# A change to a kernel

A Trainium2 kernel in Tile. Each change is traced through the code before it is run; then its result is given, and at the end why.

## The inputs

From the reference program:

~~~python
kernel_name = 'mk_seq_preln_d2_jaxref_r4_1acac3'
~~~

The reference program's inputs, by name, type and shape:

~~~text
L0_attn_x: float32 [4, 2048, 256]
L0_attn_ln1_w: float32 [256]
L0_attn_mu_r: float32 [256]
L0_attn_mu_k: float32 [256]
L0_attn_mu_v: float32 [256]
L0_attn_mu_w: float32 [256]
L0_attn_mu_g: float32 [256]
L0_attn_Wr: float32 [256, 256]
L0_attn_Wk: float32 [256, 256]
L0_attn_Wv: float32 [256, 256]
L0_attn_Wg: float32 [256, 256]
L0_attn_Wo: float32 [256, 256]
L0_attn_w0: float32 [256]
L0_attn_wA: float32 [256, 64]
L0_attn_wB: float32 [64, 256]
L0_attn_u: float32 [16, 16]
L0_attn_gn_w: float32 [16, 16]
L0_attn_gn_b: float32 [16, 16]
L0_attn_ln2_w: float32 [256]
L0_attn_ffn_w1: float32 [256, 1024]
L0_attn_ffn_w2: float32 [1024, 256]
L0_ffn_shared_up: float32 [2, 128, 256]
L0_ffn_shared_down: float32 [2, 256, 128]
L0_ffn_routed_up: float32 [16, 128, 256]
L0_ffn_routed_down: float32 [16, 256, 128]
L0_ffn_router_w: float32 [16, 256]
L1_attn_W_in: float32 [1024, 256]
L1_attn_W_conv: float32 [512, 1, 4]
L1_attn_b_conv: float32 [512]
L1_attn_W_x: float32 [32, 512]
L1_attn_W_dt: float32 [512, 512]
L1_attn_b_dt: float32 [512]
L1_attn_W_out: float32 [256, 512]
L1_attn_A_log: float32 [512, 16]
L1_attn_D: float32 [512]
L1_ffn_router_w0: float32 [256, 32]
L1_ffn_wg0: float32 [32, 256, 128]
L1_ffn_wu0: float32 [32, 256, 128]
L1_ffn_wd0: float32 [32, 128, 256]
L1_ffn_router_w1: float32 [256, 32]
L1_ffn_wg1: float32 [32, 256, 128]
L1_ffn_wu1: float32 [32, 256, 128]
L1_ffn_wd1: float32 [32, 128, 256]
~~~

## The kernel

This version passes the check below. Parts that the changes do not touch are left out, as marked.

~~~python
import numpy as np
import concourse.bacc as bacc
import concourse.bass as bass
import concourse.tile as tile
from concourse import mybir
from concourse._compat import with_exitstack
from concourse.bass_utils import run_bass_kernel_spmd
F32 = mybir.dt.float32
I32 = mybir.dt.int32
AF = mybir.ActivationFunctionType
ALU = mybir.AluOpType
AX = mybir.AxisListType
PSUM = bass.MemoryType.PSUM
DRAM = bass.MemoryType.DRAM
P = 128
D = 256
KC = D // P
TC = 512
S = TC // P
# ... lines 20 to 198 left out
class Common:
# ... lines 200 to 208 left out
        return self.c[:, col : col + P]
    def stats(self, pool, xt):
        nc = self.nc
        st = pool.tile([P, S, 6], F32, name="bn_st")
        mv = pool.tile([P, S, 2], F32, name="bn_mv")
        for s in range(S):
            nc.vector.bn_stats(st[:, s, :], xt[:, s, :])
            nc.vector.bn_aggr(mv[:, s, :], st[:, s, :])
        return mv
    def rsqrt(self, pool, v, which, name):
        r = pool.tile([P, S], F32, name=name)
        self.nc.scalar.activation(r, v, AF.Sqrt, bias=self.eps[:, which : which + 1])
        self.nc.vector.reciprocal(r, r)
        return r
    def normalize(self, out, xt, mv, rstd):
        for s in range(S):
            self.nc.vector.tensor_scalar(
                out[:, s, :], xt[:, s, :], mv[:, s, 0:1], rstd[:, s : s + 1],
                ALU.subtract, ALU.mult,
            )
    def to_features(self, psum, tok, put):
        for kc in range(KC):
            pt = psum.tile([P, TC], F32, tag="mm", name="pt")
            for s in range(S):
                self.nc.tensor.transpose(
                    pt[:, s * P : (s + 1) * P], tok[:, s, kc * P : (kc + 1) * P], self.ident
                )
            put(kc, pt)
class Plan:
    def __init__(self):
        self.steps = {}
    def at(self, step, fn, *args):
        self.steps.setdefault(step, []).append((fn, args))
    def run(self, tc):
        with tc.manual_schedule():
            for step in sorted(self.steps):
                for fn, args in self.steps[step]:
                    fn(*args)
def laying(plan, order, n, stage):
    places = sum(len(p) for p in order.values())
    seen = {}
    def lay(fn, *args):
        name = f"{stage}.{fn.__name__.strip('<>')}"
        i = seen[name] = seen.get(name, -1) + 1
        plan.at(n * places + order[name][i], fn, *args)
    return lay
class Banks:
    def __init__(self, ctx, tc, name, n):
        self.free = [
            ctx.enter_context(tc.tile_pool(name=f"{name}{i}", bufs=1, space=PSUM))
            for i in range(n)
        ]
        self.held = {}
    def take(self, shape, name):
        pool = self.free.pop(0)
        t = pool.tile(shape, F32, tag="bank", name=name)
        self.held[id(t)] = (t, pool)
        return t
    def give(self, t):
        self.free.append(self.held.pop(id(t))[1])
@with_exitstack
def rwkv_phase(ctx, tc, cm, nb, nt, x_in, x_out, w, beside):
    nc = tc.nc
    wp = ctx.enter_context(tc.tile_pool(name="a_w", bufs=1))
    p1 = ctx.enter_context(tc.tile_pool(name="a_1", bufs=1))
    p2 = ctx.enter_context(tc.tile_pool(name="a_2", bufs=2))
    p3 = ctx.enter_context(tc.tile_pool(name="a_3", bufs=3))
    p4 = ctx.enter_context(tc.tile_pool(name="a_4", bufs=4))
    sm = ctx.enter_context(tc.tile_pool(name="a_s", bufs=4))
    psum = ctx.enter_context(tc.tile_pool(name="a_ps", bufs=4, space=PSUM))
    pone = ctx.enter_context(tc.tile_pool(name="a_p1", bufs=1, space=PSUM))
    pd = ctx.enter_context(tc.tile_pool(name="a_pd", bufs=2, space=PSUM))
    dram = ctx.enter_context(tc.tile_pool(name="a_dr", bufs=3, space=DRAM))
    NJ = HD // NC
    vec = wp.tile([P, V_END], F32, name="a_vec")
    nc.scalar.dma_start(vec, w["vec"])
    sq = {}
    for n in ("Wr", "Wk", "Wv", "Wg", "Wo"):
        sq[n] = wp.tile([P, KC, D], F32, name=f"a_{n}")
        nc.scalar.dma_start(sq[n], w[n].rearrange("(c p) n -> p c n", p=P))
# ... lines 289 to 296 stand in the diff
    nc.scalar.dma_start(w1, w["w1"].rearrange("(c p) n -> p c n", p=P))
    w2 = wp.tile([P, NFF // P, D], F32, name="a_w2")
    nc.scalar.dma_start(w2, w["w2"].rearrange("(c p) n -> p c n", p=P))
    few = wp.tile([P, 4], F32, name="a_few")
    for i, v in enumerate((EPS_LN, -0.5, -1.0, EPS_RMS)):
        nc.vector.memset(few[:, i : i + 1], v)
    last = wp.tile([P, nb, KC], F32, name="a_last")
    nc.vector.memset(last, 0.0)
    state = wp.tile([P, nb, KC, NJ, NC], F32, name="a_state")
    nc.vector.memset(state, 0.0)
    def col(v, kc):
        return vec[:, v + kc : v + kc + 1]
    def rows(ap):
        return ap.rearrange("(s p) d -> p s d", p=P)
    def each(i):
        return few[:, i : i + 1].to_broadcast([P, S])
    def small(out, a, b, op):
        nc.gpsimd.tensor_tensor(out, a, b, op)
    def transposes(x, kc):
        pt = psum.tile([P, TC], F32, tag="mm", name="pt")
        for s in range(S):
            nc.tensor.transpose(
                pt[:, s * P : (s + 1) * P], x[:, s, kc * P : (kc + 1) * P], cm.ident
            )
        return pt
    plan = Plan()
    def front(n, c):
        b, t = n % nb, n // nb
        def load():
            c["x"] = p1.tile([P, S, D], F32, name="a_x")
            nc.sync.dma_start(c["x"], rows(x_in(b, t)))
            c["st"] = sm.tile([P, S, 6], F32, name="bn_st")
            c["mv"] = sm.tile([P, S, 2], F32, name="bn_mv")
        def stats(s):
            nc.vector.bn_stats(c["st"][:, s, :], c["x"][:, s, :])
            nc.vector.bn_aggr(c["mv"][:, s, :], c["st"][:, s, :])
        def scales():
            mean, var = c["mv"][:, :, 0], c["mv"][:, :, 1]
            rs, r2, sh, s2 = (
                sm.tile([P, S], F32, name=f"a_{n}") for n in ("rs", "r2", "sh", "s2")
            )
            small(rs, var, each(0), ALU.add)
            small(rs, rs, each(1), ALU.pow)
            small(r2, rs, rs, ALU.mult)
            small(r2, r2, var, ALU.mult)
            small(r2, r2, each(3), ALU.add)
            small(r2, r2, each(1), ALU.pow)
            small(r2, r2, rs, ALU.mult)
            small(sh, mean, each(2), ALU.mult)
            small(s2, sh, r2, ALU.mult)
            small(sh, sh, rs, ALU.mult)
            c["rs"], c["sh"], c["r2"], c["s2"] = rs, sh, r2, s2
        def normal(s):
            if s == 0:
                c["hn"] = p1.tile([P, S, D], F32, tag="a_hn", name="a_hn")
            nc.scalar.activation(
                c["hn"][:, s, :], c["x"][:, s, :], AF.Identity,
                bias=c["s2"][:, s : s + 1], scale=c["r2"][:, s : s + 1],
            )
        def turn(kc):
            c["pt", kc] = transposes(c["hn"], kc)
        def turned(kc):
            if kc == 0:
                c["h"] = p1.tile([P, KC, TC + 1], F32, name="a_h")
                nc.scalar.copy(c["h"][:, :, 0], last[:, b, :])
            nc.scalar.activation(
                c["h"][:, kc, 1 : TC + 1], c["pt", kc], AF.Copy, scale=col(V_LN1, kc)
            )
            if kc == KC - 1:
                nc.scalar.copy(last[:, b, :], c["h"][:, :, TC])
        def differ():
            c["xx"] = p1.tile([P, KC, TC], F32, name="a_xx")
            nc.gpsimd.tensor_tensor(
                c["xx"], c["h"][:, :, 0:TC], c["h"][:, :, 1 : TC + 1], ALU.subtract
            )
        def scaled(i, pool, tag):
            c["m", i] = pool.tile([P, KC, TC], F32, tag=tag, name="a_mix")
            for kc in range(KC):
                nc.scalar.activation(
                    c["m", i][:, kc, :], c["xx"][:, kc, :], AF.Copy, scale=col(V_MU + KC * i, kc)
                )
        def mixed(i):
            nc.gpsimd.tensor_tensor(
                c["m", i], c["m", i], c["h"][:, :, 1 : TC + 1], ALU.add
            )
        def project(name, i, mc, pool=psum, tag="mm"):
            pp = pool.tile([P, TC], F32, tag=tag, name=f"p_{name}")
            for kc in range(KC):
                nc.tensor.matmul(
                    pp, sq[name][:, kc, mc * P : (mc + 1) * P], c["m", i][:, kc, :],
                    start=(kc == 0), stop=(kc == KC - 1),
                )
            c["p", name, mc] = pp
        def take(name, mc, func):
            if mc == 0:
                c[name] = p2.tile([P, KC, TC], F32, name=f"a_{name}")
            nc.scalar.activation(c[name][:, mc, :], c["p", f"W{name}", mc], func)
        def v_out(mc):
            if mc == 0:
                c["vd"] = dram.tile([D, TC], F32, name="a_vd")
            rows_of = c["vd"][mc * P : (mc + 1) * P, :].rearrange("(i q) t -> q i t", q=NC)
# ... lines 398 to 418 stand in the diff
            else:
                nc.scalar.activation(c["d", half], c["d", half], AF.Exp, scale=-1.0)
        lay = laying(plan, RWKV_ORDER, n, "front")
        lay(load)
        for s in range(S):
            lay(stats, s)
        lay(scales)
        for s in range(S):
            lay(normal, s)
        for kc in range(KC):
            lay(turn, kc)
            lay(turned, kc)
        lay(differ)
        pools = {2: (p2, "a_m"), 1: (p2, "a_m"), 3: (p2, "a_m"), 0: (p2, "a_mr"), 4: (p1, "a_mg")}
        for k, i in enumerate((2, 1, 3, 0, 4)):
            lay(scaled, i, *pools[i])
            lay(mixed, i)
        for mc in range(KC):
            lay(project, "Wv", 2, mc)
            lay(take, "v", mc, AF.Copy)
            lay(v_out, mc)
            lay(project, "Wk", 1, mc)
            lay(take, "k", mc, AF.Copy)
            lay(project, "Wg", 4, mc)
            lay(take, "g", mc, AF.Silu)
        lay(lora_in)
        lay(lora_act)
        for half in range(KC):
            lay(decay, half)
            lay(decayed, half, 0)
            lay(decayed, half, 1)
            lay(project, "Wr", 0, half, pone, "a_r")
    def back(n, c):
        b, t = n % nb, n // nb
        def v_in(half, js):
            vb = p4.tile([P, NC, TC], F32, name="a_vb")
            src = c["vd"][half * P + js * NC, :]
            ap = bass.AP(
                c["vd"].tensor, src.offset, [[0, HD], [HD * TC, P // HD], [1, NC * TC]]
            )
            nc.sync.dma_start(vb.rearrange("p n t -> p (n t)"), ap)
            c["vb", half, js] = vb
        def enter(half, js):
            vb = c["vb", half, js]
            nc.gpsimd.tensor_tensor(
                vb, vb, c["k"][:, half : half + 1, :].to_broadcast([P, NC, TC]), ALU.mult
            )
        def begin(half, js):
            c["sc", half, js] = p3.tile([P, NC, TC + 1], F32, name="a_sc")
            nc.scalar.copy(c["sc", half, js][:, :, 0], state[:, b, half, js, :])
        def scan(half, js, j):
            sc = c["sc", half, js]
            nc.vector.tensor_tensor_scan(
                sc[:, j, 1 : TC + 1], c["d", half], c["vb", half, js][:, j, :], sc[:, j, 0:1],
                ALU.mult, ALU.add,
            )
        def read(half, js):
            sc = c["sc", half, js]
            r = c["p", "Wr", half]
            nc.vector.tensor_tensor(
                sc[:, :, 0:TC], sc[:, :, 0:TC],
                r.unsqueeze(1).to_broadcast([P, NC, TC]), ALU.mult,
            )
            nc.scalar.copy(state[:, b, half, js, :], sc[:, :, TC])
        def add(half, js):
            if js == 0:
                c["acc", half] = pone.tile([P, TC], F32, tag="a_acc", name="a_acc")
            for q in range(NC):
                nc.tensor.matmul(
                    c["acc", half][q * QB : (q + 1) * QB, :], sel[:, js, :],
                    c["sc", half, js][:, q, 0:TC],
                    start=(js == 0), stop=(js == NJ - 1),
                )
        def bonus(half):
            c["ruk", half] = p2.tile([P, TC], F32, name="a_ruk")
            nc.vector.scalar_tensor_tensor(
                c["ruk", half], c["p", "Wr", half], col(V_U, half), c["k"][:, half, :],
                ALU.mult, ALU.mult,
            )
        def bonus_sum(half):
            c["pb", half] = psum.tile([P, TC], F32, tag="mm", name="p_bonus")
# ... lines 500 to 506 left out
        def centre(half):
            c["pc", half] = psum.tile([P, TC], F32, tag="mm", name="p_cen")
# ... lines 509 to 513 left out
        def vary(half):
            c["pv", half] = psum.tile([P, TC], F32, tag="mm", name="p_var")
# ... lines 516 to 530 left out
        def reload():
            c["xb"] = p2.tile([P, S, D], F32, tag="a_xb", name="a_x")
            nc.sync.dma_start(c["xb"], rows(x_in(b, t)))
        def renormal(s):
            if s == 0:
                c["xn"] = p1.tile([P, S, D], F32, name="a_xn")
# ... lines 537 to 540 left out
        def out_of(h):
            if h == 0:
                c["x1"] = p1.tile([P, S, D], F32, name="a_x1")
            c["po", h] = psum.tile([P, 2, D], F32, tag="mm", name="a_po")
# ... lines 545 to 551 left out
        def joined(h):
            r = slice(2 * h, 2 * h + 2)
# ... lines 554 to 567 left out
        def normal(s):
            if s == 0:
                c["h2n"] = p1.tile([P, S, D], F32, tag="a_hn", name="a_h2n")
# ... lines 571 to 577 left out
        def turned(kc):
            if kc == 0:
                c["h2"] = p1.tile([P, KC, TC], F32, name="a_h2")
            nc.scalar.activation(c["h2"][:, kc, :], c["pt", kc], AF.Copy, scale=col(V_LN2, kc))
        def wide(fc):
            pf = psum.tile([P, TC], F32, tag="mm", name="p_f1")
# ... lines 584 to 589 left out
        def gelu(fc):
            if fc == 0:
                c["a"] = p1.tile([P, NFF // P, TC], F32, name="a_act")
            nc.scalar.activation(c["a"][:, fc, :], c["pf", fc], AF.Gelu)
        def narrow(s, k):
            if k == 0:
                c["pf2", s] = psum.tile([P, D], F32, tag="mm", name="a_pf")
# ... lines 597 to 607 left out
        for half in range(KC):
# ... lines 609 to 640 left out
        for kc in range(KC):
# ... lines 642 to 657 left out
def mixed_phase(ctx, tc, cm, nb, nt, x_in, x_out, edge, pos, wgt, xs, w):
# ... lines 659 to 668 left out
    p1 = ctx.enter_context(tc.tile_pool(name="c_1", bufs=1))
    wp = ctx.enter_context(tc.tile_pool(name="c_w", bufs=1))
# ... lines 671 to 689 left out
    wout = vp.tile([P, G, D], F32, name="c_wout")
    nc.scalar.dma_start(wout, w["W_out"].rearrange("(c p) n -> p c n", p=P))
    router = wp.tile([P, KC, 2 * E1], F32, name="c_router")
# ... lines 693 to 696 left out
    one = vp.tile([P, 1], F32, name="c_one")
    nc.vector.memset(one, 1.0)
    few = wp.tile([P, 1], F32, name="c_few")
    nc.vector.memset(few, -0.5)
    past = wp.tile([P, nb, G, NCONV - 1], F32, name="c_past")
    nc.vector.memset(past, 0.0)
    state = wp.tile([P, nb, G, NM, NC], F32, name="c_state")
    nc.vector.memset(state, 0.0)
    n_pages, full, shift = (wp.tile([P, 2 * E1], F32, name=f"c_{n}") for n in ("np", "full", "shift"))
    taken_pages = wp.tile([P, 2], F32, name="c_taken")
    before = wp.tile([P, S + 1, 2 * E1], F32, name="c_before")
# ... lines 708 to 710 left out
    apart = wp.tile([1, 1], F32, name="c_apart")
# ... lines 712 to 734 left out
    def by_quarters(name, pairs):
        out = banks.take([P, P], name)
        for i, (a, b) in enumerate(pairs):
            for s in range(S):
                nc.tensor.matmul(
                    out[s * QB : (s + 1) * QB, :], a, b[:, s * P : (s + 1) * P],
                    start=(i == 0), stop=(i == len(pairs) - 1), skip_group_check=True,
# ... lines 742 to 753 left out
    def norm_of(key, n, c, use, lay_use, pool=p1, tag="c_n"):
# ... lines 755 to 762 left out
        def normed(s):
            if s == 0:
                c[key, "n"] = pool.tile([P, S, D], F32, tag=tag, name=f"{key}_n")
# ... lines 766 to 773 left out
        for kc in range(KC):
            lay(turn, kc)
            lay_use(use, kc)
    def experts(n, c):
        b, t = n % nb, n // nb
        lay = laid(n, "experts")
        def load():
            c["x"] = p4.tile([P, S, D], F32, name="c_x")
# ... lines 782 to 791 left out
        def logit_out():
            c["lt"] = p1.tile([P, P], F32, name="b_lt")
# ... lines 794 to 839 left out
        def gate_out():
            gt = p1.tile([E0 * S, P], F32, tag="c_out", name="b_gt")
# ... lines 842 to 845 left out
        def weights(k, i):
            es = batches[k]
            t = p1.tile([P, 4, 2 * P], F32, name=f"b_w{i}")
# ... lines 849 to 851 left out
        def gates_in(k):
            es = [e for e in batches[k] if e >= SH0]
            c["gb", k] = p1.tile([P, 4, TC], F32, name="b_gb")
# ... lines 855 to 865 left out
        def gelu(k):
            c["act", k] = p1.tile([P, 4, TC], F32, name="b_act")
# ... lines 868 to 877 left out
        def down(k, s):
            h = s // 2
            if s % 2 == 0:
                c["pa", k, h] = banks.take([P, 2, D], "b_acc")
# ... lines 882 to 886 left out
        def added(k, h):
            r = slice(2 * h, 2 * h + 2)
# ... lines 889 to 916 left out
    def front(n, c):
        b, t = n % nb, n // nb
        lay = laid(n, "front")
        def turned(kc):
            if kc == 0:
                c["z"] = p1.tile([P, KC, TC], F32, name="c_z")
# ... lines 923 to 954 left out
        def b_out():
            bt = p1.tile([P, P], F32, tag="c_out", name="c_bt")
# ... lines 957 to 969 left out
        def soft(g, i):
            if i == 0:
                c["e", g] = p1.tile([P, TC], F32, name="c_e")
# ... lines 973 to 975 left out
            else:
                c["p1", g] = banks.take([P, TC], "p_1")
                nc.scalar.activation(c["p1", g], c["e", g], AF.Identity, bias=one[:, 0:1])
                c["ln", g] = p1.tile([P, TC], F32, name="c_ln")
                nc.scalar.activation(c["ln", g], c["p1", g], AF.Ln)
        def lost(g):
            nc.vector.scalar_tensor_tensor(
                c["e", g], c["p1", g], one[:, 0:1], c["e", g], ALU.subtract, ALU.subtract
            )
            banks.give(c["p1", g])
        def less(g):
            nc.gpsimd.tensor_tensor(c["e", g], c["ln", g], c["e", g], ALU.subtract)
        def dt(g):
            c["dt", g] = p1.tile([P, TC], F32, name="c_dt")
# ... lines 990 to 993 left out
        def dx(g):
            c["dx", g] = p1.tile([P, TC], F32, name="c_dx")
# ... lines 996 to 1021 left out
    def back(n, c):
# ... lines 1023 to 1045 left out
        def taken_res(g):
            if g == 0:
                c["res"] = p1.tile([P, G, TC], F32, name="c_res")
# ... lines 1049 to 1054 left out
        def enter(g, m, h):
            if h == 0:
                c["u", g, m] = p3.tile([P, NC, TC], F32, name="c_u")
            r = slice(2 * h, 2 * h + 2)
# ... lines 1059 to 1076 left out
        def add(g, m):
            if m == 0:
                c["acc", g] = banks.take([P, TC], "p_y")
            for q in range(NC):
                nc.tensor.matmul(
                    c["acc", g][q * QB : (q + 1) * QB, :], red, c["u", g, m][:, q, :],
                    start=(m == 0), stop=(m == NM - 1), skip_group_check=True,
# ... lines 1084 to 1090 left out
        def out_of(s):
            h = s // 2
            if s % 2 == 0:
                c["po", h] = banks.take([P, 2, D], "p_out")
# ... lines 1095 to 1099 left out
        def summed(h):
            r = slice(2 * h, 2 * h + 2)
# ... lines 1102 to 1157 left out
                c["both"] = l1.tile([P, S, 2 * E1], F32, name="c_both")
                nc.vector.tensor_tensor(c["both"], c["hot", 0], c["X"][:, 0, :, :], ALU.add)
# ... lines 1160 to 1177 left out
        def take_pages():
# ... lines 1179 to 1186 left out
            for g in range(2):
                e = slice(g * E1, (g + 1) * E1)
# ... lines 1189 to 1198 left out
        def note_pages():
# ... lines 1200 to 1203 left out
            half = slice(n % 2 * 2 * E1, (n % 2 + 1) * 2 * E1)
# ... lines 1205 to 1212 left out
            nc.vector.tensor_tensor(c["both"], far, tiles(ahead), ALU.mult)
            nc.vector.tensor_tensor(row, row, tiles(shift), ALU.add)
            nc.vector.tensor_tensor(row, row, c["both"], ALU.add)
# ... lines 1216 to 1298 left out
def grouped_phase(ctx, tc, cm, n, x_in, x_mid, x_out, edge, pos, wgt, xs, w):
    nc = tc.nc
    npg = blocks(n * S)
    p1 = ctx.enter_context(tc.tile_pool(name="d_1", bufs=1))
# ... lines 1303 to 1310 left out
    ys = [dram.tile([npg * P, D], F32, name=f"d_ys{g}") for g in range(2)]
    kept = {}
    def keep(g, i):
        t = wps[(3 * g + i) % 4].tile([P, E1 * D], F32, tag="kept", name=f"d_w{g}{i}")
        part = E1 * D // 4
        for k in range(4):
            cols = slice(k * part, (k + 1) * part)
# ... lines 1318 to 1321 left out
    owner = p1.tile([1, 2, npg], I32, name="d_owner")
    inside = []
    for j in range(n // 2):
        t = p1.tile([P, npg], F32, name=f"d_in{j}")
# ... lines 1326 to 1329 left out
    for g in range(2):
# ... lines 1331 to 1336 left out
        nc.vector.tensor_scalar_mul(owner[:, g, :], own, float(D))
# ... lines 1338 to 1340 left out
    at = plan.at
    def rows(ap):
        return ap.rearrange("(s p) d -> p s d", p=P)
    def work(g, q, c):
        r = slice(q * S * P, (q + 1) * S * P)
        def load():
            c["x"] = p3.tile([P, S, D], F32, name="d_xb")
# ... lines 1348 to 1362 left out
        def experts_of():
            _, c["e"] = nc.values_load_multi_w_load_instructions(
                owner[0:1, g, q * S : (q + 1) * S], engines=[mybir.EngineType.PE],
                min_val=0, max_val=(E1 - 1) * D, skip_runtime_bounds_check_because="a page has one of E1 experts",
            )
        def part(j, i):
            return kept[g, i][:, bass.ds(c["e"][j], D)]
        def wide(h):
            c["pw", h] = banks.take([P, 2, D], "d_pw")
# ... lines 1372 to 1383 left out
        def times(h):
            js = slice(2 * h, 2 * h + 2)
# ... lines 1386 to 1397 left out
        def narrow(h):
            c["po", h] = banks.take([P, 2, D], "d_po")
# ... lines 1400 to 1404 left out
        def out(h):
            if h == 0:
                c["y"] = p2.tile([P, S, D], F32, name="d_yb")
# ... lines 1408 to 1425 left out
        for kc in range(KC):
# ... lines 1427 to 1434 left out
    def combine(g, i, c):
        src, dst = ((x_in, x_mid), (x_mid, x_out))[g]
        def load():
            c["x"] = p3.tile([P, S, D], F32, name="d_x")
            nc.sync.dma_start(c["x"], rows(src(i)))
        def fetch(s):
            for k in range(K1):
                j = (i * S + s) * 2 + g
                c["y", s, k] = yp.tile([P, D], F32, name="d_y")
# ... lines 1444 to 1470 left out
def layers(tc, nb, nt, w, out):
# ... lines 1472 to 1475 left out
    with (
        tc.tile_pool(name="const", bufs=1) as pool,
        tc.tile_pool(name="between", bufs=1, space=DRAM) as dram,
    ):
# ... lines 1480 to 1483 left out
        def chunks(name):
            made = [dram.tile([TC, D], F32, name=f"{name}_{i}") for i in range(n)]
# ... lines 1486 to 1489 left out
        xs = [dram.tile([rows, D], F32, name=f"xs{g}_dr") for g in range(2)]
        def beside(b, t):
            part = rows // n
            i = (b * nt + t) * part
            for g in range(2):
                nc.sync.dma_start(
                    xs[g][i : i + part, :].rearrange("(j p) d -> p j d", p=P),
                    zero.unsqueeze(1).to_broadcast([P, part // P, D]),
# ... lines 1498 to 1500 left out
        with tc.tile_pool(name="zero", bufs=1) as zp:
            zero = zp.tile([P, D], F32, name="zero_sb")
# ... lines 1503 to 1519 left out
    same = (head[:, None] == head[None, :]).astype(np.float32)
# ... lines 1521 to 1538 left out
def host_layouts(inputs):
# ... lines 1540 to 1556 left out
    rows = np.arange(D).reshape(KC, P // HD, HD).transpose(0, 2, 1).reshape(-1)
    for n in ("Wr", "Wk", "wB"):
# ... lines 1559 to 1562 left out
    for n in ("Wr", "Wk", "wA", "wB"):
# ... lines 1564 to 1571 left out
    w["mvec"] = np.concatenate(
        [grouped(s["W_conv"])] + [columns(s[n]) for n in ("b_conv", "b_dt", "D")]
# ... lines 1574 to 1579 left out
    for g in range(2):
# ... lines 1581 to 1584 left out
        w[f"experts{g}"] = (
            w[f"experts{g}"].reshape(E1, P, KC + 1, D).transpose(2, 1, 0, 3).reshape(KC + 1, P, E1 * D)
# ... lines 1587 to 1604 left out
~~~

## The check

Each version is built for the chip and then run in the instruction-level simulator with its race detector on. The run must end, and the outputs must be finite and agree with the reference within bounds. A version can fail by a data race, a semaphore race, a deadlock, NaN or inf, wrong values, a read of memory that it has not written, or a refusal by the build. The simulator fills memory that was never written with NaN and refuses most reads of bytes that still belong to an earlier tile. Tile gives a tile its slot at its first write; tiles of one tag take their slots in the order in which the code first writes them, while other ready work may be reordered; a deadlock over slots is found when the kernel is built.

## Change 1, to the kernel above

~~~diff
--- before.py
+++ after.py
@@ -289,8 +289,11 @@
     lora = w["wA"].shape[1]
     wa = wp.tile([P, KC, lora], F32, name="a_wA")
     nc.scalar.dma_start(wa, w["wA"].rearrange("(c p) n -> p c n", p=P))
-    wb = wp.tile([lora, D], F32, name="a_wB")
-    nc.scalar.dma_start(wb, w["wB"])
+    assert 2 * lora == P
+    TH = TC // 2
+    wb = wp.tile([P, D], F32, name="a_wB")
+    for i in range(2):
+        nc.scalar.dma_start(wb[i * lora : (i + 1) * lora, :], w["wB"])
     sel = wp.tile([P, NJ, QB], F32, name="a_sel")
     nc.scalar.dma_start(sel, w["consts"][:, C_SEL:C_RED].rearrange("p (j m) -> p j m", j=NJ))
     w1 = wp.tile([P, KC, NFF], F32, name="a_w1")
@@ -398,21 +401,26 @@
             for q in range(NC):
                 nc.scalar.dma_start(rows_of[q], c["v"][q * QB : (q + 1) * QB, mc, :])
         def lora_in():
-            pl = psum.tile([P, TC], F32, tag="mm", name="p_lora")
+            pl = psum.tile([P, TH], F32, tag="mm", name="p_lora")
             for kc in range(KC):
-                nc.tensor.matmul(
-                    pl[:lora, :], wa[:, kc, :], c["m", 3][:, kc, :],
-                    start=(kc == 0), stop=(kc == KC - 1),
-                )
+                for i in range(2):
+                    nc.tensor.matmul(
+                        pl[i * lora : (i + 1) * lora, :], wa[:, kc, :],
+                        c["m", 3][:, kc, i * TH : (i + 1) * TH],
+                        start=(kc == 0), stop=(kc == KC - 1), skip_group_check=True,
+                    )
             c["pl"] = pl
         def lora_act():
-            c["tw"] = p1.tile([lora, TC], F32, name="a_tw")
-            nc.scalar.activation(c["tw"], c["pl"][:lora, :], AF.Tanh)
+            c["tw"] = p1.tile([P, TH], F32, name="a_tw")
+            nc.scalar.activation(c["tw"], c["pl"], AF.Tanh)
         def decay(half):
             c["d", half] = pd.tile([P, TC], F32, name="a_d")
-            nc.tensor.matmul(
-                c["d", half], wb[:, half * P : (half + 1) * P], c["tw"], start=True, stop=True
-            )
+            for i in range(2):
+                r = slice(i * lora, (i + 1) * lora)
+                nc.tensor.matmul(
+                    c["d", half][:, i * TH : (i + 1) * TH], wb[r, half * P : (half + 1) * P],
+                    c["tw"][r, :], start=True, stop=True,
+                )
         def decayed(half, i):
             if i == 0:
                 nc.scalar.activation(c["d", half], c["d", half], AF.Exp, bias=col(V_W0, half))
~~~

### Trace

1. The hunks, in order.
 - Hunk 1: `wb` grows from `[lora, D]` to `[P, D]` in pool `wp` and is filled by two DMAs of the same `w["wB"]`, at partitions 0 and `lora`. `assert 2 * lora == P` and `TH = TC // 2` = 256 are added.
 - Hunk 2a, `lora_in`: `pl` becomes `[P, TH]` in tag "mm". There are four matmuls instead of two, with outputs at partitions 0 and `lora` and `skip_group_check=True`.
 - Hunk 2b, `lora_act`: `c["tw"]` becomes `[P, TH]` in `p1`, with one Tanh over the whole tile.
 - Hunk 2c, `decay`: two matmuls per half, contracting over partitions `r`, each writing 256 columns of the `pd` tile `c["d", half]`.

2. The assert. `lora = w["wA"].shape[1]`, and P = 128, so the assert needs lora = 64. The host lines that build `wA` are left out, but the inputs give `L0_attn_wA` as `[256, 64]`. The new code depends on 64, and the trace takes lora = 64.

3. `wb` loads. For i = 0, `wb[0:64, :]` is written, and for i = 1 `wb[64:128, :]`; both come from a source of `[64, 256]`. Are any of the 128 rows left unwritten? The two slices cover 0 to 127 once each. The destinations are disjoint, so no order between the DMAs is needed. The only reader printed is `decay`, whose `wb[r, ...]` slices lie wholly inside one load each. Tile orders the read after the load. Bytes per partition stay 256 × 4 = 1024. This closes.

4. `lora_in`, by hand.
 - kc = 0, i = 0: output `pl[0:64, 0:256]`, stationary `wa[:, 0, :]` of 128 × 64, moving `c["m", 3][:, 0, 0:256]`, start.
 - kc = 0, i = 1: output `pl[64:128, :]`, moving columns 256 to 511, start.
 - kc = 1, i = 0 and i = 1: the same outputs, stop.
 
 Does the second start wipe the bits of the first open group? In the Trainium skill's PSUM page a first matmul clears the bank's bits only on the 32-partition quadrants written. Group 0 holds quadrants 0 and 1, group 1 holds quadrants 2 and 3. They are disjoint, so the kc = 1 matmuls accumulate properly.

5. Can these four matmuls collide in the bank? All contract over the full 128 partitions, so no two use different row tiles. They differ by column tile, at output partitions 0 and 64, both legal starts. Different column tiles may use one bank on disjoint partitions. The `skip_group_check=True` form is also the one in `by_quarters`, where several partition groups interleave. This place closes.

6. `pl` as a slot of "mm". The tile is 256 × 4 = 1024 bytes per partition, within one 2 KiB bank, and the tag's other tiles are 2048 bytes, so the slot size is unchanged. Every partition and each of the 256 columns of `pl` is written before the Tanh: rows 0 to 63 by i = 0, rows 64 to 127 by i = 1. The Tanh reads exactly `[128, 256]`.

7. `c["tw"]`. Rows 0 to 63 hold the 64 lora features for tokens 0 to 255, rows 64 to 127 the same features for tokens 256 to 511. Size falls from 2048 to 1024 bytes per partition. Its first write is the whole-tile activation, so no NaN byte is left for `decay`.

8. `decay`, operands.
 - i = 0: `r` = 0:64, stationary `wb[0:64, half*128 : half*128+128]`, moving `tw[0:64, :]`, output `d[:, 0:256]`.
 - i = 1: `r` = 64:128, stationary `wb[64:128, ...]`, moving `tw[64:128, :]`, output `d[:, 256:512]`.
 
 The stationary and moving operands start at the same partition, 0 or 64, so both are legal row positions. The arithmetic is right: rows 64 to 127 of `wb` repeat `wB`, and `tw` there carries the later tokens. Feature order is unchanged, so columns 256 to 511 of `d` get the right values.

9. `decay`, bits. Each matmul has `start=True, stop=True`. The second start clears the bits of the whole 2 KiB bank on all four quadrants, including columns 0 to 255. Is the first result harmed? Bits are cleared and data are not, and nothing accumulates later into columns 0 to 255. The readers are ScalarE and VectorE, which ignore the bits. This closes.

10. `decay`, the two writes against each other. `c["d", half]` is `[128, 512]` F32, exactly 2048 bytes, one bank. Matmul i = 0 contracts partitions 0 to 63 (row tile at 0) and matmul i = 1 partitions 64 to 127 (row tile at 64). Both write partitions 0 to 127, so every quadrant of the same bank; only the columns differ. Does anything keep them apart? They are consecutive on TensorE, with no other instruction between them in `decay`. Their output bytes are disjoint, and i = 1 reads nothing that i = 0 writes, so there is no data dependency either.

11. Is queue order enough? MATMULs start and complete in program order, but the Trainium skill's TensorE page has matmuls on different row groups running concurrently, starting about 4 ns apart. Its PSUM page says different row tiles may not access one bank at the same time, that software must synchronise them, and that two such writes of one tiling mode into one bank and quadrant raise the collision. Disjoint columns therefore give no cover. Under Tile, these two TensorE instructions on one bank get queue order only, and that does not suffice across their row tiles; a PSUM tile of its own for each row tile would keep them apart, but here both share `c["d", half]`.

12. Frequency. The pair is issued for half = 0 and half = 1 of every chunk n, so it does not need a rare schedule: 256 moving columns per matmul leave a long overlap. The old code had one matmul per half, hence no second row tile.

13. `decayed` and later readers. The Exp over `c["d", half]` touches the whole tile and depends on both matmuls, so cross-engine order remains. The `laying` counts are unchanged, since each function is laid the same number of times; `RWKV_ORDER` still matches.

14. Weighing. The values, coverage, space and accumulation bits close. The fault left is in `decay`: two unsynchronised TensorE writes from row tiles 0 and 64 into one PSUM bank and the same quadrants, met at the first chunk's half 0. The lora width and whether the simulator models overlap of row tiles are the remaining uncertainties. The forecast is a PSUM bank conflict reported as a data race.

Verdict before the run: it fails with a data race (chance of passing: 23 in 100).

### Result

The version failed with a data race.

~~~text
PsumBankConflict: PSUM bank conflict (core 0): PE WRITE(a_d_348) and the earlier PE WRITE(a_d_348) both use PSUM bank 6, partitions 0-31, and nothing orders them: the earlier instruction is PE instruction #29 and engine PE is only synchronized with PE instructions through #28. PSUM collision: two Tensor Engine matmuls from different row tiles (stationary operands at SBUF partitions 0 and 64, tiling mode 64x128) write the same PSUM bank quadrant (partitions 0-127 and 0-127) without ordering. The PE array runs different row tiles of one tiling mode concurrently; on trn2 this is NRT error 1004 (PSUM_COLLISION) at 4 or more fp32 columns per matmul and silently wrong sums at 1-2 columns.
Prior Instruction I-349 :  PE Matmult wait:S[Activation_49]>=31 out=[dt.float32@a_d_348_set:[[512, 128], [1, 256]]] in=[dt.float32@a_tw_342_set:[[256, 64], [1, 256]], dt.float32@a_wB_169_set:[[256, 64], [1, 128]]] start_tensor_calc=True stop_tensor_calc=True tile_size=(64, 128) tile_position=(0, 0)  update:S[PE_49]++1
Current Instruction I-350 :  PE Matmult wait:S[DMAHW2_49]>=32 out=[dt.float32@a_d_348_set+256:[[512, 128], [1, 256]]] in=[dt.float32@a_tw_342_set+16384:[[256, 64], [1, 256]], dt.float32@a_wB_169_set+16384:[[256, 64], [1, 128]]] start_tensor_calc=True stop_tensor_calc=True tile_size=(64, 128) tile_position=(64, 0)  update:S[PE_49]++1
~~~

## Trying a fix

Steps 10 and 11 found this fault. I-349, PE instruction #29, is `decay` with i = 0 at tile_position=(0, 0); I-350 is i = 1 at (64, 0), writing `a_d_348_set+256`. Both use bank 6, and PE is synchronized only through #28.

~~~diff
--- before.py
+++ after.py
@@ -292,7 +292,8 @@
     assert 2 * lora == P
     TH = TC // 2
-    wb = wp.tile([P, D], F32, name="a_wB")
+    wb = wp.tile([P, 2, D], F32, name="a_wB")
+    nc.vector.memset(wb, 0.0)
     for i in range(2):
-        nc.scalar.dma_start(wb[i * lora : (i + 1) * lora, :], w["wB"])
+        nc.scalar.dma_start(wb[i * lora : (i + 1) * lora, i, :], w["wB"])
     sel = wp.tile([P, NJ, QB], F32, name="a_sel")
     nc.scalar.dma_start(sel, w["consts"][:, C_SEL:C_RED].rearrange("p (j m) -> p j m", j=NJ))
@@ -417,8 +418,7 @@
             c["d", half] = pd.tile([P, TC], F32, name="a_d")
             for i in range(2):
-                r = slice(i * lora, (i + 1) * lora)
                 nc.tensor.matmul(
-                    c["d", half][:, i * TH : (i + 1) * TH], wb[r, half * P : (half + 1) * P],
-                    c["tw"][r, :], start=True, stop=True,
+                    c["d", half][:, i * TH : (i + 1) * TH], wb[:, i, half * P : (half + 1) * P],
+                    c["tw"], start=True, stop=True,
                 )
         def decayed(half, i):
~~~

Both `decay` matmuls now contract all 128 partitions, so they share one row tile and queue order suffices. Zeros in the other 64 rows of `wb` cancel the other token half, since Tanh is finite. `wb` takes 2048 bytes and `tw` 1024, the same 3072 as before the change, and PSUM is untouched. Tile orders the loads after the memset. A later fault hidden by the first is the small remaining risk. Chance of passing: 91 in 100.

The patched version passed the check.

The run confirms that two `decay` matmuls contracting all 128 partitions may write one bank in queue order; the patched version was not run on a chip. The patch cures the fault and keeps the single Tanh and the halved `tw`. It gives up the 64-partition contractions and their overlap, doubles `wb` to 2048 bytes per partition, and makes its loads wait for a memset. The printed code shows no second place to mend.

## Why change 1 failed

The deciding rule is in the Trainium skill's PSUM page: different row tiles may not write one bank and quadrant at once, and software must order them. Before the change, `decay` issued one matmul per half, so its bank had a single row tile.

The failing version would meet this fault on a chip too: the page measured such writes raising error 1004 at four or more fp32 columns, and here there are 256. This kernel on a chip: not run.

The trace in hindsight. The forecast was right, and by the real cause. Steps 10 and 11 decided it, and they hold.

Step 6 is false in one detail: not all of the other "mm" tiles are 2048 bytes, since `a_pf` is `[P, D]` F32, 1024 bytes. Its conclusion stands, because a slot takes the size of the tag's largest tile and tiles such as `pt` are 2048 bytes.

Step 2 rested on left-out host lines for lora = 64; the message's operands of 64 partitions settle it. Step 13 leaned on the unseen `RWKV_ORDER`, though the laid calls are indeed unchanged. Step 14's doubt whether the simulator models row tiles is settled: it does.

Step 11 names a PSUM tile for each row tile as the way out. The patched version shows another: with one row tile, both matmuls may stay in the same bank. It also keeps the `lora_in` writes of steps 4 and 5 and the two starts of step 9, which supports those closings for the simulator only.

To carry over. When a change makes matmuls of one tiling mode use different row tiles, for instance by contracting over partition slices that start at different row positions, check that they write no PSUM bank and quadrant in common, or that a wait or an explicit drain orders them; disjoint columns of one bank and TensorE queue order do not separate row tiles of one tiling mode.
